# A change to a kernel

A Trainium2 kernel in raw Bass. Each change is traced through the code before it is run; then its result is given, and at the end why.

## The inputs

From the reference program:

~~~python
kernel_name = 'mk_lm_tower_d1_tok_ids256_r4_4ba8a2'
~~~

The reference program's inputs, by name, type and shape:

~~~text
x: int32 [4, 512]
fside_BS_continuous_positions: float32 [4, 512]
L0_tok_emb: float32 [64, 64]
L0_tok_locality_shapes: float32 [64, 4]
L0_tok_w1: float32 [128, 64, 7]
L0_tok_b1: float32 [128]
L0_tok_w2: float32 [64, 128, 5]
L0_tok_b2: float32 [64]
L0_tok_w3: float32 [1, 64, 3]
L0_tok_b3: float32 [1]
L0_tok_multiscale_widths: float32 [4]
L0_tok_scale_weights: float32 [4]
L0_attn_f_in_proj_w: float32 [256, 64]
L0_attn_f_in_proj_b: float32 [256]
L0_attn_f_x_proj_w: float32 [384, 128]
L0_attn_f_x_proj_b: float32 [384]
L0_attn_f_dt_bias: float32 [128]
L0_attn_f_A_log: float32 [128, 16]
L0_attn_f_D_skip: float32 [128]
L0_attn_f_out_proj_w: float32 [64, 128]
L0_attn_f_out_proj_b: float32 [64]
L0_attn_b_in_proj_w: float32 [256, 64]
L0_attn_b_in_proj_b: float32 [256]
L0_attn_b_x_proj_w: float32 [384, 128]
L0_attn_b_x_proj_b: float32 [384]
L0_attn_b_dt_bias: float32 [128]
L0_attn_b_A_log: float32 [128, 16]
L0_attn_b_D_skip: float32 [128]
L0_attn_b_out_proj_w: float32 [64, 128]
L0_attn_b_out_proj_b: float32 [64]
L0_attn_norm_w: float32 [64]
L0_attn_norm_b: float32 [64]
L0_attn_conv_w: float32 [64, 1, 3]
L0_attn_conv_b: float32 [64]
L0_ffn_attention_mask: float32 [8, 1, 1, 1024]
L0_ffn_wr: float32 [64, 1]
L0_ffn_br: float32 [1]
L0_ffn_w1: float32 [64, 256]
L0_ffn_b1: float32 [256]
L0_ffn_w2: float32 [256, 64]
L0_ffn_b2: float32 [64]
~~~

## The kernel

This version passes the check below. Parts that the changes do not touch are left out, as marked.

~~~python
from contextlib import ExitStack
import numpy as np
import concourse.bass as bass
from concourse import mybir
ALU = mybir.AluOpType
ACT = mybir.ActivationFunctionType
F32 = mybir.dt.float32
BF16 = mybir.dt.bfloat16
I32 = mybir.dt.int32
BATCH, SEQ, D = 4, 512, 64
VOCAB = 64
HID = 128
K1, K2, K3 = 7, 5, 3
KD = 3
SCALES = 4
ST = SEQ // 128
TILES = BATCH * ST
DI, HEADS, P_DIM, N_DIM = 128, 8, 16, 16
G = 4
PL = P_DIM // G
FF = 256
CAP = SEQ // 2 - 1
UNITS = 2 * BATCH
# ... lines 24 to 38 stand in the diff
    at, out = 0, {}
    for name, n in parts:
        out[name] = (at, at + n)
        at += n
    return out, at
W128, W128_N = columns(
    [("tok_w1", PAIRS * HID), ("embloc", D + 4), ("tok_w2", K2 * D), ("tok_b1", 1), ("b3", 1), ("widths", SCALES), ("sw", SCALES), ("br", 1),
     ("ffn_w2", 2 * D), ("ffn_b1", 2)]
    + [(f"{d}_{n}", k) for d in "fb" for n, k in
       (("xp_dt", DI), ("xp_B", DI), ("xp_C", DI), ("in_bx", 1), ("in_bz", 1), ("xp_bdt", 1), ("dt_bias", 1),
        ("xp_bB", 1), ("xp_bC", 1), ("D_skip", 1), ("A_log", P_DIM), ("out_w", D))])
W64, W64_N = columns(
# ... lines 51 to 56 stand in the diff
def make_plan():
    plan = {}
    def add(u, slot, name, v):
        plan.setdefault((u, slot), []).append((name, v))
    def steps(v, u, s, *which):
        for k, n in which:
            add(u, s + k, n, v)
    ln1 = ((0, "ln1_center"), (1, "ln1_square"), (2, "ln1_var"), (3, "ln1_rstd"), (4, "ln1_out"))
    front_in = ((0, "in_proj_x"), (1, "in_proj_z"))
# ... lines 66 to 72 left out
           (6, "ffn_rank_sum"), (7, "ffn_mask"), (8, "ffn_up"), (9, "ffn_gelu"), (10, "ffn_down"), (11, "ffn_out"))
    last_ffn = ((0, "ffn_route"), (1, "ffn_route_copy"), (2, "ffn_col"), (3, "ffn_col_copy"), (3, "ffn_up"),
                (3, "ffn_rank"), (4, "ffn_gelu"), (5, "ffn_rank_sum"), (6, "ffn_down"), (6, "ffn_mask"), (7, "ffn_out"))
# ... lines 76 to 83 stand in the diff
        if v >= 1:
            steps(v - 1, v, 5, *(post_f if v - 1 < BATCH else post_b))
        if v + 2 < BATCH:
# ... lines 87 to 93 left out
        if v - 2 >= BATCH:
            steps(v - 2, v, 4, *ffn)
        if v + 2 < UNITS:
            steps(v + 2, v, 14, *front_in)
# ... lines 98 to 107 stand in the diff
                "conv": ["cv"], "ffn_route": ["w"], "ffn_col": ["wc"], "ffn_rank_sum": ["rank"],
                "ffn_up": ["up0", "up1"], "ffn_down": ["y"]}
def number_fills():
    out, k = {}, 0
    for slot in SLOTS:
# ... lines 113 to 118 left out
def build(nc, ids, w64, w128, pos, const, out):
    with ExitStack() as ctx:
        def sb(name, shape, dt=F32):
            return ctx.enter_context(nc.sbuf_tensor(name, shape, dt))
        def sem(name):
            return ctx.enter_context(nc.semaphore(name))
        bank = [ctx.enter_context(nc.psum_tensor(f"bank{i}", [128, 512], F32)) for i in range(8)]
        gathered, ctx_logit, conv_ps, field_ps = bank[0:3], bank[3], bank[4:8], bank[0:2]
        dt_rep, dx_rep, y_ps, shared = bank[0:2], bank[2:4], bank[4:6], bank[6:8]
        ids_sb = sb("ids_sb", [128, BATCH, SEQ], I32)
        w64_sb = sb("w64_sb", [64, W64_N])
        w128_sb = sb("w128_sb", [128, W128_N])
        const_sb = sb("const_sb", [128, C128_N])
        pos_sb = sb("pos_sb", [128, BATCH, SEQ])
        def w64c(name, k=None):
            a, b = W64[name]
            return w64_sb[:, a:b] if k is None else w64_sb[:, a + k:a + k + 1]
        def w128c(name, k=None):
            a, b = W128[name]
            return w128_sb[:, a:b] if k is None else w128_sb[:, a + k:a + k + 1]
        def constc(name):
            a, b = C128[name]
            return const_sb[:, a:b]
        tok_w2 = w128c("tok_w2").rearrange("c (k o) -> c k o", k=K2)
        sel = constc("sel").rearrange("r (l n) -> r l n", l=PL)
        ssum = constc("ssum").rearrange("r (l n) -> r l n", l=PL)
# ... lines 145 to 155 stand in the diff
        inv_w = sb("inv_w", [128, TILES, SCALES])
        neg_half = sb("neg_half", [128, TILES, SCALES])
        amp_exp = sb("amp_exp", [128, TILES])
# ... lines 159 to 162 left out
        neg_b3 = sb("neg_b3", [128, 1])
        ctx_exp = sb("ctx_exp", [128, TILES])
# ... lines 165 to 167 left out
        amps = sb("amps", [128, TILES, SCALES, D])
        hid1 = sb("hid1", [HID, BATCH, SEQ + K2 - 1])
        hid2 = amps[0:D, :, :, :].rearrange("p j s e -> p (j s e)")[:, 0:BATCH * (SEQ + K3 - 1)].rearrange(
            "p (b t) -> p b t", b=BATCH)
        xd = sb("xd", [128, RX, SEQ])
        xd2 = sb("xd2", [128, 2, SEQ])
        nearest = sb("nearest", [128, SCALES, SEQ])
        turn = sb("turn", [128, RT, SCALES, SEQ])
        env = sb("env", [128, RE, SCALES, SEQ])
# ... lines 177 to 183 stand in the diff
        s_pad = sem("s_pad")
        s_gather = sem("s_gather")
        s_ampexp = sem("s_ampexp")
        s_param = sem("s_param")
# ... lines 188 to 192 left out
        s_conv3 = sem("s_conv3")
        s_negb3 = sem("s_negb3")
        s_ctxexp = sem("s_ctxexp")
        s_amps = sem("s_amps")
        s_xd = sem("s_xd")
        s_xd2 = sem("s_xd2")
        s_turn = sem("s_turn")
        s_env = sem("s_env")
        s_sin = sem("s_sin")
        s_wave = sem("s_wave")
        s_field = sem("s_field")
        s_fielddone = sem("s_fielddone")
        s_h1 = sem("s_h1")
# ... lines 206 to 215 left out
        S = {n: sem("s_" + n) for n in names}
        s_stack = [sem(f"s_stack{g}") for g in range(G)]
# ... lines 218 to 221 left out
        s_drive = sem("s_drive")
        s_state = sem("s_state")
        s_hc = sem("s_hc")
        s_ysum = sem("s_ysum")
        arena = [turn[:, i, :, :].rearrange("p s t -> p (s t)") for i in range(RT)]
# ... lines 227 to 261 stand in the diff
        out_bc = sb("out_bc", [D, 1])
        diag = sb("diag", [D, KD, D])
        neg_A = sb("neg_A", [128, 2, P_DIM])
        dt_b = sb("dt_b", [128, 2])
# ... lines 266 to 278 stand in the diff
                    if v >= 1:
                        sp_.wait_ge(s_dtrep, P_DIM * (v - 1) + PL * (g + 1))
                        sp_.wait_ge(s_dxrep, P_DIM * (v - 1) + PL * (g + 1))
# ... lines 282 to 284 left out
            for b in range(BATCH):
                sp_.wait_ge(S["out"], b + 1)
                sp_.dma_start(out[:, b, :], ffin[:, b % 2, :]).then_inc(s_outdma[b % 2], 16)
# ... lines 288 to 290 left out
        def _(pe):
            mm = nc.tensor.matmul
# ... lines 293 to 308 left out
            def conv2(b):
                pe.wait_ge(s_hid1, b + 1)
                for k in range(K2):
                    last = mm(conv_ps[b][0:D, :], tok_w2[:, k, :], hid1[:, b, k:k + SEQ], start=k == 0, stop=k == K2 - 1)
                last.then_inc(s_conv2, 1)
            def conv3(b):
                if b == 0:
                    pe.wait_ge(s_load[1], 16)
                    pe.wait_ge(s_load[3], 16)
                    mm(ctx_logit[0:D, TILES:TILES + 1], centering, w64c("f_out_b"), start=True, stop=True)
                pe.wait_ge(s_hid2, b + 1)
                for t in range(ST):
                    for k in range(K3):
                        last = mm(ctx_logit[:, b * ST + t:b * ST + t + 1],
                                  hid2[:, b, t * 128 + k:t * 128 + k + 128], w64c("w3", k),
                                  start=k == 0, stop=k == K3 - 1)
                last.then_inc(s_conv3, 1)
# ... lines 326 to 344 stand in the diff
                    pe.wait_ge(s_evac[k % 2], k // 2)
                for i, (lhsT, rhs) in enumerate(pairs):
                    last = mm(shared[k % 2][0:rows, 0:rhs.shape[-1]], lhsT, rhs, start=i == 0, stop=i == len(pairs) - 1)
                last.then_inc(s_fill[k % 2], 1)
            def small(name, v):
                d, b = divmod(v, BATCH)
                D_ = "fb"[d]
                if name == "ln1_center":
                    fill("m1", v, D, [(centering, h1[:, b, :])])
                elif name == "conv":
                    pe.wait_ge(S["diag"], 1)
# ... lines 356 to 362 stand in the diff
                        x = xn[:, b, 1:SEQ + 1]
                    else:
                        pe.wait_ge(S["y1n"], b + 1)
# ... lines 366 to 376 left out
                    fill("C", v, 128, [(w128c(D_ + "_xp_C"), xi[:, v % 3, :])])
                elif name == "out_proj":
                    pe.wait_ge(S["gate"], v + 1)
# ... lines 380 to 392 stand in the diff
                elif name == "ffn_col":
                    evacuated(pe, "w", v)
                    k = FILL["wc", v]
                    pe.wait_ge(s_evac[k % 2], k // 2)
                    for t in range(ST):
                        last = nc.tensor.transpose(shared[k % 2][:, t:t + 1], wrow[0:1, 0, t * 128:(t + 1) * 128], constc("one")[0:1, :])
                    last.then_inc(s_fill[k % 2], 1)
                elif name == "ffn_rank_sum":
# ... lines 401 to 403 left out
                    for t in range(ST):
                        mm(shared[k % 2][0:D, :], ones_bf[:, :], bits[t], start=t == 0, stop=False, skip_group_check=True)
                        last = mm(shared[k % 2][0:D, t * 128:(t + 1) * 128], ones_bf[:, :], tie[:, t, :], start=False,
# ... lines 407 to 416 left out
            def replicate(q, c):
                v, p = divmod(c, P_DIM)
                g, l = divmod(p, PL)
# ... lines 420 to 425 stand in the diff
            def sum_n(c):
                v, p = divmod(c, P_DIM)
                g, l = divmod(p, PL)
                if p == 0 and v >= 2:
                    pe.wait_ge(S["gate"], v - 1)
# ... lines 431 to 437 stand in the diff
                    c = u * P_DIM + s
                    if c == 0:
# ... lines 440 to 453 left out
        def _(ve):
            v_ = nc.vector
            chain = [0]
            def link(ins):
                chain[0] += 1
                ins.then_inc(s_dve, 1)
                ve.wait_ge(s_dve, chain[0])
# ... lines 461 to 465 left out
            v_.memset(hid2[:, :, 0:1], 0.0)
            v_.memset(hid2[:, :, SEQ + 1:SEQ + 2], 0.0)
# ... lines 468 to 474 stand in the diff
            v_.tensor_tensor(first_split[:, 2, :], first_rest[:, 0, :], first_split[:, 1, :], ALU.subtract).then_inc(s_first, 1)
            ve.wait_ge(s_load[0], 16)
            ve.wait_ge(s_load[3], 16)
            ve.wait_ge(s_pad, 1)
# ... lines 479 to 483 left out
            for k in range(3):
                n = min(6, TILES - 6 * k)
# ... lines 486 to 497 stand in the diff
            link(v_.tensor_scalar(width[:, :, :], width[:, :, :], 1e-5, None, ALU.add))
            link(v_.reciprocal(inv_w[:, :, :], width[:, :, :]))
            v_.scalar_tensor_tensor(neg_half[:, :, :], inv_w[:, :, :], -0.5, inv_w[:, :, :], ALU.mult, ALU.mult).then_inc(s_param, 1)
            v_.tensor_scalar(neg_b3[:, :], w128c("b3"), -1.0, None, ALU.mult).then_inc(s_negb3, 1)
            for d in range(2):
                last = v_.tensor_tensor(dt_b[:, d:d + 1], w128c("fb"[d] + "_xp_bdt"), w128c("fb"[d] + "_dt_bias"), ALU.add)
            last.then_inc(S["bias"], 1)
            link(v_.tensor_tensor(sw2[:, :], w128c("sw"), w128c("sw"), ALU.mult))
            ve.wait_ge(s_ampexp, 1)
# ... lines 507 to 513 stand in the diff
                link(v_.reciprocal(ctx_sig[:, :], ctx_den[:, :]))
                link(v_.tensor_tensor(ctx_w[:, :, :], over_scales(ctx_sig[:, :]), scale_w[:, :, :], ALU.mult))
                for b in range(BATCH):
# ... lines 517 to 553 stand in the diff
                return shared[k % 2], s_evac[k % 2]
            def small(name, v):
# ... lines 556 to 561 stand in the diff
                elif name == "dt_out":
                    ve.wait_ge(S["sp_parts"], v + 1)
                    if v:
                        ve.wait_ge(S["rest2"], 2 * v)
                        for g in range(G):
                            ve.wait_ge(s_stack[g], 16 * SPLITS * v)
                    link(v_.tensor_tensor(sp2[:, 0, :], sp[:, 2, :], sp2[:, 0, :], ALU.subtract))
                    v_.tensor_tensor(dt[:, 0, :], sp2[:, 0, :], sp[:, 1, :], ALU.add).then_inc(S["dt"], 1)
                elif name == "dtx_out":
                    ve.wait_ge(S["dt"], v + 1)
                    v_.tensor_tensor(dtx[:, 0, :], dt[:, 0, :], xi[:, v % 3, :], ALU.mult).then_inc(S["dtx"], 1)
                elif name == "gate":
                    if v:
                        filled(ve, "o", v - 1)
                    ve.wait_ge(s_ysum, P_DIM * (v + 1))
                    link(v_.scalar_tensor_tensor(gated[:, 0, :], xi[:, v % 3, :], w128c(D_ + "_D_skip"), y_ps[v % 2][:, :],
                                                 ALU.mult, ALU.add))
# ... lines 579 to 585 stand in the diff
                    ve.wait_ge(S["h1c"], b + 1)
                    v_.scalar_tensor_tensor(h1[:, b, :], ps[0:D, ::-1], w64c("b_out_b"), h1[:, b, :], ALU.add, ALU.add)\
# ... lines 588 to 594 stand in the diff
                elif name == "ffn_mask":
                    ps, ev = read("rank", v)
                    v_.scalar_tensor_tensor(mask[:, :], ps[0:D, :], CAP - 0.5, wrow[0:D, 0, :], ALU.is_lt, ALU.mult).then_inc(ev, 1)
                elif name == "ffn_rank":
                    evacuated(ve, "w", v)
                    evacuated(ve, "wc", v)
                    for t in range(ST):
# ... lines 602 to 605 left out
                        last = v_.scalar_tensor_tensor(tie[:, t, :], wrow[:, 0, here], wcol[:, t:t + 1], constc("tri"),
                                                       ALU.is_equal, ALU.mult)
                    last.then_inc(S["rankbits"], 1)
                elif name == "ffn_out":
                    ps, ev = read("y", v)
                    if b >= 2:
                        ve.wait_ge(s_outdma[b % 2], 16 * (b // 2))
                    evacuated(ve, "rank", v)
                    v_.scalar_tensor_tensor(ffin[:, b % 2, :], ps[0:D, :], w64c("ffn_b2"), mask[:, :], ALU.add, ALU.mult)\
                        .then_inc(ev, 1)
            def drive_step(c):
                v = c // P_DIM
# ... lines 618 to 632 stand in the diff
                    c = u * P_DIM + s
                    if c == 0:
# ... lines 635 to 639 left out
        def _(ac):
            act = nc.scalar.activation
            chain = [0]
            def link(ins):
# ... lines 644 to 708 stand in the diff
                return shared[k % 2], s_evac[k % 2]
            def rstd(product, v, out_):
                ps, ev = read(product, v)
                act(out_, ps[0:D, :], ACT.Ln, bias=constc("eps")[0:D, :]).then_inc(ev, 1)
                evacuated(ac, product, v)
            def small(name, v):
                d, b = divmod(v, BATCH)
                D_ = "fb"[d]
                if name == "ln1_square":
# ... lines 718 to 729 stand in the diff
                        ps, ev = read(product, v)
                        act(to[:, v % 3, :], ps[:, :], ACT.Silu, bias=w128c(D_ + bias)).then_inc(ev, 1)
                    nc.scalar.preload_act_table_set("natural_log_exp_and_others")
                elif name == "softplus_arg":
                    ps, ev = read("dt", v)
                    if v:
                        ac.wait_ge(S["dt"], v)
                    act(sp[:, 0, :], ps[:, :], ACT.Abs, bias=dt_b[:, d:d + 1]).then_inc(S["sp_arg"], 1)
                    act(sp[:, 1, :], ps[:, :], ACT.Relu, bias=dt_b[:, d:d + 1]).then_inc(ev, 1)
                elif name == "softplus_log":
# ... lines 740 to 743 left out
                    ps, ev = read("B", v)
# ... lines 745 to 747 left out
                elif name == "C_out":
                    ps, ev = read("C", v)
                    if v >= 2:
                        ac.wait_ge(s_hc, P_DIM * (v - 1))
                    act(Ct[:, v % 2, :], ps[:, :], ACT.Identity, bias=w128c(D_ + "_xp_bC")).then_inc(ev, 1)
                elif name == "conv_out":
                    ps, ev = read("cv", v)
                    act(hacc[:, b, :], ps[0:D, :], ACT.Copy).then_inc(ev, 1)
                elif name == "ln2_square":
# ... lines 757 to 781 stand in the diff
                        evacuated(ac, "rank", v - 1)
                    act(wrow[:, 0, :], ps[:, :], ACT.Identity, bias=w128c("br")).then_inc(ev, 1)
                elif name == "conv_gelu":
                    evacuated(ac, "cv", BATCH - 1)
                    act(hacc[:, :, :], hacc[:, :, :], ACT.Gelu, bias=w64c("conv_b")).then_inc(S["cgelu"], 1)
                    nc.scalar.preload_act_table_set("natural_log_exp_and_others")
                elif name == "ffn_gelu":
                    if b:
                        filled(ac, "y", v - 1)
                    for i in range(2):
                        ps, ev = read(f"up{i}", v)
                        act(ffh[:, i, :], ps[:, :], ACT.Gelu_apprx_tanh, bias=w128c("ffn_b1", i)).then_inc(ev, 1)
                    nc.scalar.preload_act_table_set("natural_log_exp_and_others")
            def decay_step(c):
                d, p = c // P_DIM // BATCH, c % P_DIM
                ac.wait_ge(s_dtrep, c + 1)
# ... lines 798 to 804 stand in the diff
                    c = u * P_DIM + s
                    if c == 0:
                        for k in range(LEAD_DECAY):
                            decay_step(k)
                    if c + LEAD_DECAY < UNITS * P_DIM:
                        decay_step(c + LEAD_DECAY)
# ... lines 811 to 825 stand in the diff
                    upper = cut(1)[:, q, :].bitcast(BF16).rearrange("p (t w) -> p t w", w=2)[:, :, 1]
                    tt(rest[:, q, :], cut(1)[:, q, :], upper, ALU.subtract).then_inc(S["rest"], 1)
                    po.wait_ge(S["rest"], 2 * v + q + 1)
                    upper = rest[:, q, :].bitcast(BF16).rearrange("p (t w) -> p t w", w=2)[:, :, 1]
                    tt(rest2[:, q, :], rest[:, q, :], upper, ALU.subtract).then_inc(S["rest2"], 1)
                elif name == "conv_add":
                    po.wait_ge(S["cgelu"], 1)
                    tt(h1[:, v, :], h1[:, v, :], hacc[:, v, :], ALU.add).then_inc(S["h1c"], 1)
                elif name == "residual":
                    po.wait_ge(S["xn3"], b + 1)
                    tt(h1[:, b, :], h1[:, b, :], xn[:, b, 1:SEQ + 1], ALU.add).then_inc(S["hx"], 1)
                elif name == "ffn_out":
                    evacuated(po, "y", v)
                    po.wait_ge(S["hx"], b + 1)
                    tt(ffin[:, b % 2, :], ffin[:, b % 2, :], h1[:, b, :], ALU.add).then_inc(S["out"], 1)
            def read_out(c):
                v = c // P_DIM
                if c % P_DIM == 0:
                    evacuated(po, "C", v)
                po.wait_ge(s_state, c + 1)
# ... lines 846 to 852 stand in the diff
                    read_out(u * P_DIM + s)
def constants():
# ... lines 855 to 864 left out
    c["place"] = np.tile(line.reshape(ST, 128).T, (1, BATCH))
# ... lines 866 to 928 left out
~~~

## The check

Each version is built for the chip and then run in the instruction-level simulator with its race detector on. The run must end, and the outputs must be finite and agree with the reference within bounds. A version can fail by a data race, a semaphore race, a deadlock, NaN or inf, wrong values, a read of memory that it has not written, or a refusal by the build. The simulator fills memory that was never written with NaN and refuses most reads of bytes that still belong to an earlier tile. The race detector takes semaphore waits and drains, with what follows from them, as order. Queue order serves between TensorE's matmuls and transposes, except in the row-tile case below; on another engine it does not order a compute instruction's write after an earlier compute instruction's read, whatever the distance. It also counts as data races, when nothing orders them, two engines on one PSUM bank and 32-partition quadrant, reads included; two matmuls from different row tiles of one tiling mode into one bank and quadrant; and two Pool instructions in which different Q7 cores both read or both write the same 16 partitions, the cores being counted from each operand's start partition. A wait on an engine's compute instruction covers its earlier compute instructions. Most reads of SBUF or PSUM bytes last written under another tensor's name are refused, padding included.

## Change 1, to the kernel above

~~~diff
--- before.py
+++ after.py
@@ -24,15 +24,16 @@
 LN_EPS = 1e-5
 ROUND = 1.5 * 2.0 ** 23
 TWO_PI = 6.283185
-RE = 8
-RT = 4
+RE = 6
+RT = 6
 RX = 3
+SLOTS_PER_TILE = 5
 SPLITS = 3
 PAIRS = (K1 + 1) // 2
-RC = 4
-RD = 6
-RS = 6
-RH = 7
+RC = 6
+RD = 8
+RS = 8
+RH = 8
 LEAD_DT, LEAD_DECAY = 3, 2
 LAG = 5
 def columns(parts):
@@ -51,6 +52,7 @@
     [("w3", K3), ("b2", 1), ("norm_w", 1), ("norm_b", 1),
      ("conv_w", KD), ("conv_b", 1), ("ffn_w1", FF), ("wr", 128), ("ffn_b2", 1)]
     + [(f"{d}_{n}", k) for d in "fb" for n, k in (("in_wx", DI), ("in_wz", DI), ("out_b", 1))])
+FIRST = PAIRS * HID + D + 4
 C128, C128_N = columns(
     [("sel", PL * 128), ("ssum", PL * 32), ("tri", 128), ("place", TILES), ("eps", 1), ("one", 1), ("mean", D), ("centering", D),
      ("eye", D), ("vocab", 1)])
@@ -76,8 +78,8 @@
     steps(0, -1, 0, *ln1)
     steps(0, -1, 5, *front_in)
     steps(0, -1, 7, *front)
-    steps(1, -1, 9, *ln1)
-    steps(1, -1, 14, *front_in)
+    steps(1, -1, 13, *ln1)
+    steps(1, -1, 18, *front_in)
     for v in range(UNITS):
         if v + 1 < UNITS:
             steps(v + 1, v, 0, *front)
@@ -98,10 +100,18 @@
     steps(UNITS - 2, UNITS, 0, *ffn)
     steps(UNITS - 1, UNITS, 0, *post_b)
     steps(UNITS - 1, UNITS, 9, *last_ffn)
-    slots = [(-1, s) for s in range(16)] + [(u, s) for u in range(UNITS) for s in range(P_DIM)]
+    slots = [(-1, s) for s in range(ST * SLOTS_PER_TILE)] + [(u, s) for u in range(UNITS) for s in range(P_DIM)]
     slots += [(UNITS, s) for s in range(32)]
     return plan, slots
 PLAN, SLOTS = make_plan()
+CORE_SLOTS = [slot for slot in SLOTS if slot[0] >= 0]
+def early_steps(j, ahead):
+    batch = range(TILES - ST, TILES)
+    groups = [k for k in batch if min(max(k + ahead, 0), TILES - 1) == j]
+    return [step for k in groups for s in range(SLOTS_PER_TILE)
+            for step in PLAN.get((-1, (k - batch[0]) * SLOTS_PER_TILE + s), [])]
+AHEAD_PE, AHEAD_ACT, AHEAD_POOL, AHEAD_DVE = -1, 1, 1, 2
+AMPS_AT = 7
 SHARED_FILLS = {"ln1_center": ["m1"], "ln1_var": ["v1"], "in_proj_x": ["xi"], "in_proj_z": ["z"], "x_proj_dt": ["dt"],
                 "x_proj_B": ["B"],
                 "x_proj_C": ["C"], "out_proj": ["o"], "ln2_var": ["v2"], "ln3_center": ["m3"], "ln3_var": ["v3"],
@@ -145,11 +155,12 @@
         mean64 = constc("mean")[0:D, :]
         centering = constc("centering")[0:D, :]
         hot = sb("hot", [128, BATCH, SEQ + K1 - 1], BF16)
-        first = w128_sb[:, 0:PAIRS * HID + D + 4]
-        first_rest = sb("first_rest", [128, 2, PAIRS * HID + D + 4])
-        first_split = sb("first_split", [128, SPLITS, PAIRS * HID + D + 4], BF16)
+        first = w128_sb[:, 0:FIRST]
+        first_rest = sb("first_rest", [128, 2, FIRST])
+        first_split = sb("first_split", [128, SPLITS, FIRST], BF16)
         loc = sb("loc", [128, TILES, D + 4])
         center = sb("center", [128, TILES])
+        neg_center = sb("neg_center", [128, TILES])
         absw = sb("absw", [128, TILES])
         phase = sb("phase", [128, TILES])
         width = sb("width", [128, TILES, SCALES])
@@ -177,7 +188,7 @@
         h1 = sb("h1", [D, BATCH, SEQ])
         xn = sb("xn", [D, BATCH, SEQ + 2])
         y1n = ids_sb[0:D, :, :].bitcast(F32)
-        s_load = [sem(f"s_load{i}") for i in range(5)]
+        s_load = [sem(f"s_load{i}") for i in range(6)]
         s_hot = sem("s_hot")
         s_first = sem("s_first")
         s_firsthi = sem("s_firsthi")
@@ -227,35 +238,31 @@
         arena += [env[:, i, :, :].rearrange("p s t -> p (s t)") for i in range(RE)]
         def cut(i, rows=128):
             return arena[i][0:rows, :].rearrange("p (a t) -> p a t", t=SEQ)
-        xi = cut(8)[:, 1:4]
-        zs = cut(0)[:, 0:3]
-        dt = cut(1)[:, 0:1]
-        dtx = cut(1)[:, 1:2]
-        rest = cut(1)[:, 2:4]
-        rest2 = nearest[:, 0:2, :]
+        xi, sp2 = cut(RT + RE - 2)[:, 0:3], cut(RT + RE - 2)[:, 3:4]
+        zs, gated = cut(RT + RE - 1)[:, 0:3], cut(RT + RE - 1)[:, 3:4]
+        dt, dtx, rest = (cut(RT - 2)[:, i:i + n] for i, n in ((0, 1), (1, 1), (2, 2)))
+        sp = cut(RT - 1)[:, 0:3]
+        hot_f = hot[:, :, :].rearrange("p b t -> p (b t)").bitcast(F32)
+        ln1_x, ln1_sq, ln1_r = hot_f[0:D, 0:SEQ], hot_f[0:D, SEQ:2 * SEQ], cut(RT - 1, D)[:, 3, :]
+        Bt, Ct = hid1[:, 0:2, 0:SEQ], hid1[:, 2:4, 0:SEQ]
+        rest2 = first_rest[:, :, 0:SEQ]
         stack = amps[:, :, :, :].rearrange("p j s e -> p (j s e)").rearrange("p (q g t) -> p q g t", q=2, g=G)
         stack_hi = amps[:, :, :, :].rearrange("p j s e -> p (j s e)").bitcast(BF16).rearrange(
             "p (q g t w) -> p q g t w", q=2, g=G, w=2)[:, :, :, :, 1]
-        Bt = cut(2)[:, 0:2]
-        Ct = cut(2)[:, 2:4]
-        decay = [cut(3)[:, i, :] for i in range(4)] + [nearest[:, i, :] for i in (2, 3)]
-        drive = cut(4)
-        state = [cut(5)[:, i, :] for i in range(4)] + [xd2[:, i, :] for i in range(2)]
-        hc = [cut(6)[:, i, :] for i in range(4)] + [xd[:, i, :] for i in range(RX)]
-        gated = cut(7)[:, 0:1]
-        sp = cut(7)[:, 1:4]
-        sp2 = cut(8)[:, 0:1]
-        ln_a = cut(9, D)
-        ln_b = cut(10, D)
-        hacc = cut(11, D)
+        pool_ = [cut(i)[:, k, :] for i in (*range(RT - 2), *range(RT, RT + RE - 2)) for k in range(4)]
+        hacc = cut(RT + RE - 3, D)
+        pool_ = pool_[:-4]
+        ln_a, ln_b = (cut(RT + RE - 4, D)[:, 2 * i:2 * i + 2] for i in range(2))
+        pool_ = pool_[:-4] + [nearest[:, i, :] for i in range(4)] + [xd[:, i, :] for i in range(RX)] + [xd2[:, i, :] for i in range(2)]
+        decay, drive, state, hc = ([pool_.pop(0) for _ in range(n)] for n in (RD, RC, RS, RH))
         wrow = pos_sb[:, 0:1, :]
         bits = [hot[:, t, 0:SEQ] for t in range(ST)]
         tie = sb("tie", [128, ST, 128], BF16)
         ones_bf = sb("ones_bf", [128, D], BF16)
         wcol = sb("wcol", [128, ST])
         ffh = pos_sb[:, 1:3, :]
-        ffin = hid1[0:D, :, 0:SEQ]
-        mask = hid1[0:D, 2, 0:SEQ]
+        ffin = hacc[:, 0:2, :]
+        mask = hacc[:, 2, :]
         sel_bf = sb("sel_bf", [128, PL, 128], BF16)
         out_wc = sb("out_wc", [128, D])
         out_wsum = sb("out_wsum", [128, 1])
@@ -266,13 +273,14 @@
         block = ctx.enter_context(nc.Block())
         @block.sync
         def _(sp_):
-            sp_.dma_start(w128_sb[:, :], w128).then_inc(s_load[2], 16)
+            sp_.dma_start(first, w128[:, 0:FIRST]).then_inc(s_load[5], 16)
             sp_.dma_start(const_sb[:, :], const).then_inc(s_load[3], 16)
             sp_.dma_start(ids_sb[:, :, :], ids).then_inc(s_load[0], 16)
+            sp_.dma_start(w128_sb[:, FIRST:], w128[:, FIRST:]).then_inc(s_load[2], 16)
             sp_.dma_start(w64_sb[:, :], w64).then_inc(s_load[1], 16)
             sp_.dma_start(pos_sb[:, :, :], pos).then_inc(s_load[4], 16)
             sources = (cut(1)[:, 0:2], cut(1)[:, 2:4], rest2)
-            sp_.wait_ge(S["sel"], 2)
+            sp_.wait_ge(s_field, TILES)
             for v in range(UNITS):
                 sp_.wait_ge(S["rest2"], 2 * v + 2)
                 for g in range(G):
@@ -326,19 +334,6 @@
             for conv in (conv1, conv2, conv3):
                 for b in range(BATCH):
                     conv(b)
-            for j in range(TILES):
-                b, t = divmod(j, ST)
-                if t == 0:
-                    pe.wait_ge(s_amps, b + 1)
-                    if b >= 2:
-                        pe.wait_ge(s_h1, b - 1)
-                pe.wait_ge(s_wave, j + 1)
-                for s in range(SCALES):
-                    last = mm(field_ps[b % 2][0:D, :], amps[:, j, s, :], env[:, j % RE, s, :],
-                              start=t == 0 and s == 0, stop=t == ST - 1 and s == SCALES - 1)
-                last.then_inc(s_field, 1)
-            pe.wait_ge(s_h1, BATCH)
-            pe.wait_ge(S["sel"], 2)
             def fill(product, v, rows, pairs):
                 k = FILL[product, v]
                 if k >= 2:
@@ -356,7 +351,7 @@
                     fill("cv", v, D, [(diag[:, k, :], xn[:, b, k:k + SEQ]) for k in range(KD)])
                 elif name == "ln1_var":
                     evacuated(pe, "m1", v)
-                    fill("v1", v, D, [(mean64, ln_b[:, 0, :])])
+                    fill("v1", v, D, [(mean64, ln1_sq)])
                 elif name in ("in_proj_x", "in_proj_z"):
                     if d == 0:
                         pe.wait_ge(S["xn"], b + 1)
@@ -380,13 +375,13 @@
                     fill("o", v, D, [(w128c("b_out_w") if d else out_wc[:, :], gated[:, 0, :])])
                 elif name == "ln2_var":
                     evacuated(pe, "o", v)
-                    fill("v2", v, D, [(mean64, ln_b[:, 1, :])])
+                    fill("v2", v, D, [(mean64, ln_b[:, 0, :])])
                 elif name == "ln3_center":
                     evacuated(pe, "o", v)
                     fill("m3", v, D, [(centering, h1[:, b, :])])
                 elif name == "ln3_var":
                     evacuated(pe, "m3", v)
-                    fill("v3", v, D, [(mean64, ln_b[:, 1, :])])
+                    fill("v3", v, D, [(mean64, ln_b[:, 0, :])])
                 elif name == "ffn_route":
                     pe.wait_ge(S["xn3"], b + 1)
                     fill("w", v, 128, [(w64c("wr"), xn[:, b, 1:SEQ + 1])])
@@ -420,6 +415,8 @@
                 rep, made, used = ((dt_rep, s_dtrep, s_decay), (dx_rep, s_dxrep, s_drive))[q]
                 if l == 0:
                     pe.wait_ge(s_stack[g], 16 * SPLITS * (v + 1))
+                    if v == 0:
+                        pe.wait_ge(S["sel"], g + 2)
                 if c >= 2:
                     pe.wait_ge(used, c - 1)
                 mm(rep[c % 2][:, :], sel_bf[:, l, :], stack_hi[:, q, g, :], start=True, stop=True).then_inc(made, 1)
@@ -431,7 +428,21 @@
                 pe.wait_ge(s_hc, c + 1)
                 mm(y_ps[v % 2][32 * g:32 * g + 32, :], ssum[:, l, :], hc[c % RH], start=l == 0, stop=l == PL - 1,
                    tile_position=(0, 32 * g)).then_inc(s_ysum, 1)
-            for u, s in SLOTS:
+            for j in range(TILES):
+                b, t = divmod(j, ST)
+                if t == 0:
+                    pe.wait_ge(s_amps, b + 1)
+                    if b >= 2:
+                        pe.wait_ge(s_h1, b - 1)
+                pe.wait_ge(s_wave, j + 1)
+                for s in range(SCALES):
+                    last = mm(field_ps[b % 2][0:D, :], amps[:, j, s, :], env[:, j % RE, s, :],
+                              start=t == 0 and s == 0, stop=t == ST - 1 and s == SCALES - 1)
+                last.then_inc(s_field, 1)
+                for name, v in early_steps(j, AHEAD_PE):
+                    small(name, v)
+            pe.wait_ge(s_h1, BATCH)
+            for u, s in CORE_SLOTS:
                 for name, v in PLAN.get((u, s), []):
                     small(name, v)
                 if 0 <= u < UNITS:
@@ -468,7 +479,7 @@
             v_.memset(xn[:, :, 0:1], 0.0)
             v_.memset(ones_bf[:, :], 1.0)
             v_.memset(xn[:, :, SEQ + 1:SEQ + 2], 0.0).then_inc(s_pad, 1)
-            ve.wait_ge(s_load[2], 16)
+            ve.wait_ge(s_load[5], 16)
             ve.wait_ge(s_firsthi, 1)
             link(v_.tensor_tensor(first_rest[:, 0, :], first, first_split[:, 0, :], ALU.subtract))
             link(v_.tensor_copy(first_split[:, 1, :], first_rest[:, 0, :]))
@@ -486,12 +497,14 @@
                 ve.wait_ge(s_gather, 6 * k + n)
                 last = v_.tensor_copy(loc[:, 6 * k:6 * k + n, :], gathered[k][:, 0:n * (D + 4)].rearrange("p (j e) -> p j e", j=n))
             link(last)
+            ve.wait_ge(s_load[2], 16)
             def over_scales(a):
                 return a.unsqueeze(2).to_broadcast([128, TILES, SCALES])
             def over_tiles(a):
                 return a.unsqueeze(1).to_broadcast([128, TILES, SCALES])
             lshift, lwidth, lamp, lphase = (loc[:, :, D + k] for k in range(4))
-            v_.scalar_tensor_tensor(center[:, :], lshift, 0.05, constc("place"), ALU.mult, ALU.add)
+            link(v_.scalar_tensor_tensor(center[:, :], lshift, 0.05, constc("place"), ALU.mult, ALU.add))
+            v_.tensor_scalar(neg_center[:, :], center[:, :], -1.0, None, ALU.mult)
             v_.tensor_scalar(phase[:, :], lphase, 0.5, 0.25, ALU.mult, ALU.add)
             link(v_.scalar_tensor_tensor(absw[:, :], lwidth, -1.0, lwidth, ALU.mult, ALU.max))
             link(v_.tensor_tensor(width[:, :, :], over_scales(absw[:, :]), over_tiles(w128c("widths")), ALU.mult))
@@ -507,7 +520,15 @@
             link(v_.tensor_scalar(amp_den[:, :], amp_exp[:, :], 1.0, None, ALU.add))
             link(v_.reciprocal(amp_scale[:, :], amp_den[:, :]))
             link(v_.tensor_tensor(scale_w[:, :, :], over_scales(amp_scale[:, :]), over_tiles(sw2[:, :]), ALU.mult))
-            ve.wait_ge(s_load[4], 16)
+            v_.memset(sel_bf[SPLITS * 32:128, :, :], 0.0)
+            v_.tensor_copy(sel_bf[0:SPLITS * 32, :, :], sel[0:SPLITS * 32, :, :]).then_inc(S["sel"], 1)
+            ve.wait_ge(s_load[1], 16)
+            link(v_.tensor_reduce(out_wsum[:, :], w128c("f_out_w"), mybir.AxisListType.X, ALU.add))
+            link(v_.tensor_scalar(out_wsum[:, :], out_wsum[:, :], -1.0 / D, None, ALU.mult))
+            v_.tensor_scalar(out_wc[:, :], w128c("f_out_w"), out_wsum[:, :], None, ALU.add).then_inc(S["outwc"], 1)
+            for k in range(KD):
+                last = v_.tensor_scalar(diag[:, k, :], constc("eye")[0:D, :], w64c("conv_w", k), None, ALU.mult)
+            last.then_inc(S["diag"], 1)
             def amplitudes():
                 ve.wait_ge(s_ctxexp, 1)
                 link(v_.tensor_scalar(ctx_den[:, :], ctx_exp[:, :], 1.0, None, ALU.add))
@@ -517,37 +538,6 @@
                     js = slice(b * ST, (b + 1) * ST)
                     v_.tensor_tensor(amps[:, js, :, :], loc[:, js, 0:D].unsqueeze(2).to_broadcast([128, ST, SCALES, D]),
                                      ctx_w[:, js, :].unsqueeze(3).to_broadcast([128, ST, SCALES, D]), ALU.mult).then_inc(s_amps, 1)
-            for j in range(TILES):
-                b = j // ST
-                if j >= RX:
-                    ve.wait_ge(s_xd2, j - RX + 1)
-                if j >= RT:
-                    ve.wait_ge(s_wave, j - RT + 1)
-                v_.tensor_scalar(xd[:, j % RX, :], pos_sb[:, b, :], center[:, j:j + 1], None, ALU.subtract).then_inc(s_xd, 1)
-                ve.wait_ge(s_xd, j + 1)
-                for s in range(SCALES):
-                    last = v_.tensor_scalar(turn[:, j % RT, s, :], xd[:, j % RX, :], inv_w[:, j, s:s + 1], phase[:, j:j + 1],
-                                            ALU.mult, ALU.add)
-                link(last)
-                link(v_.tensor_scalar(nearest[:, :, :], turn[:, j % RT, :, :], ROUND, -ROUND, ALU.add, ALU.add))
-                v_.tensor_tensor(turn[:, j % RT, :, :], turn[:, j % RT, :, :], nearest[:, :, :], ALU.subtract).then_inc(s_turn, 1)
-                ve.wait_ge(s_turn, j + 1)
-                if j == RT:
-                    amplitudes()
-            ve.wait_ge(s_field, TILES)
-            ve.wait_ge(s_sin, TILES)
-            for tile in decay:
-                last = v_.memset(tile[:, 0:1], 0.0)
-            last.then_inc(S["A"], 1)
-            v_.memset(stack[SPLITS * 32:128, :, :, :], 0.0).then_inc(S["sel"], 1)
-            v_.memset(sel_bf[SPLITS * 32:128, :, :], 0.0)
-            v_.tensor_copy(sel_bf[0:SPLITS * 32, :, :], sel[0:SPLITS * 32, :, :]).then_inc(S["sel"], 1)
-            link(v_.tensor_reduce(out_wsum[:, :], w128c("f_out_w"), mybir.AxisListType.X, ALU.add))
-            link(v_.tensor_scalar(out_wsum[:, :], out_wsum[:, :], -1.0 / D, None, ALU.mult))
-            v_.tensor_scalar(out_wc[:, :], w128c("f_out_w"), out_wsum[:, :], None, ALU.add).then_inc(S["outwc"], 1)
-            for k in range(KD):
-                last = v_.tensor_scalar(diag[:, k, :], constc("eye")[0:D, :], w64c("conv_w", k), None, ALU.mult)
-            last.then_inc(S["diag"], 1)
             def read(product, v):
                 k = FILL[product, v]
                 filled(ve, product, v)
@@ -556,6 +546,9 @@
                 d, b = divmod(v, BATCH)
                 D_ = "fb"[d]
                 if name == "dt_log1p":
+                    if v == 0:
+                        ve.wait_ge(s_field, ST * (BATCH - 1))
+                        ve.wait_ge(s_wave, ST * (BATCH - 1))
                     ve.wait_ge(S["sp_abs"], v + 1)
                     link(v_.tensor_scalar(sp2[:, 0, :], sp[:, 0, :], 1.0, -1.0, ALU.add, ALU.add))
                     link(v_.tensor_tensor(sp2[:, 0, :], sp2[:, 0, :], sp[:, 0, :], ALU.subtract))
@@ -579,7 +572,7 @@
                     v_.tensor_tensor(gated[:, 0, :], gated[:, 0, :], zs[:, v % 3, :], ALU.mult).then_inc(S["gate"], 1)
                 elif name == "ln2_scale":
                     ve.wait_ge(S["rstd2"], b + 1)
-                    v_.scalar_tensor_tensor(ln_b[:, 1, :], ln_a[:, 1, :], w64c("norm_w"), ln_b[:, 3, :], ALU.mult, ALU.mult)\
+                    v_.scalar_tensor_tensor(ln_b[:, 0, :], ln_a[:, 0, :], w64c("norm_w"), ln_b[:, 1, :], ALU.mult, ALU.mult)\
                         .then_inc(S["sc2"], 1)
                 elif name == "h2":
                     ps, ev = read("o", v)
@@ -588,7 +581,7 @@
                         .then_inc(ev, 1)
                 elif name == "ln3_out":
                     ve.wait_ge(S["rstd3"], b + 1)
-                    v_.tensor_tensor(xn[:, b, 1:SEQ + 1], ln_a[:, 2, :], ln_b[:, 3, :], ALU.mult).then_inc(S["xn3"], 1)
+                    v_.tensor_tensor(xn[:, b, 1:SEQ + 1], ln_a[:, 1, :], ln_b[:, 1, :], ALU.mult).then_inc(S["xn3"], 1)
                 elif name == "ffn_col_copy":
                     ps, ev = read("wc", v)
                     v_.tensor_copy(wcol[:, :], ps[:, 0:ST]).then_inc(ev, 1)
@@ -618,15 +611,39 @@
                 if c % P_DIM == 0:
                     evacuated(ve, "B", v)
                 ve.wait_ge(s_dxrep, c + 1)
-                v_.tensor_tensor(drive[:, c % RC, :], dx_rep[c % 2][:, :], Bt[:, v % 2, :], ALU.mult).then_inc(s_drive, 1)
+                v_.tensor_tensor(drive[c % RC], dx_rep[c % 2][:, :], Bt[:, v % 2, :], ALU.mult).then_inc(s_drive, 1)
             def scan_step(c):
                 ve.wait_ge(s_decay, c + 1)
                 ve.wait_ge(s_drive, c + 1)
                 if c >= RS:
                     ve.wait_ge(s_hc, c - RS + 1)
-                v_.tensor_tensor_scan(state[c % RS], decay[c % RD], drive[:, c % RC, :], 0.0,
+                v_.tensor_tensor_scan(state[c % RS], decay[c % RD], drive[c % RC], 0.0,
                                       ALU.mult, ALU.add).then_inc(s_state, 1)
-            for u, s in SLOTS:
+            ve.wait_ge(s_load[4], 16)
+            for j in range(TILES):
+                b = j // ST
+                if j >= RX:
+                    ve.wait_ge(s_turn, j - RX + 1)
+                if j >= RT:
+                    ve.wait_ge(s_wave, j - RT + 1)
+                v_.tensor_scalar(xd[:, j % RX, :], pos_sb[:, b, :], center[:, j:j + 1], None, ALU.subtract).then_inc(s_xd, 1)
+                ve.wait_ge(s_xd, j + 1)
+                for s in range(SCALES):
+                    last = v_.tensor_scalar(turn[:, j % RT, s, :], xd[:, j % RX, :], inv_w[:, j, s:s + 1], phase[:, j:j + 1],
+                                            ALU.mult, ALU.add)
+                link(last)
+                link(v_.tensor_scalar(nearest[:, :, :], turn[:, j % RT, :, :], ROUND, -ROUND, ALU.add, ALU.add))
+                v_.tensor_tensor(turn[:, j % RT, :, :], turn[:, j % RT, :, :], nearest[:, :, :], ALU.subtract).then_inc(s_turn, 1)
+                ve.wait_ge(s_turn, j + 1)
+                if j == AMPS_AT:
+                    amplitudes()
+                for name, v in early_steps(j, AHEAD_DVE):
+                    small(name, v)
+            ve.wait_ge(s_field, TILES)
+            for tile in decay:
+                last = v_.memset(tile[:, 0:1], 0.0)
+            last.then_inc(S["A"], 1)
+            for u, s in CORE_SLOTS:
                 for name, v in PLAN.get((u, s), []):
                     small(name, v)
                 if 0 <= u < UNITS:
@@ -644,65 +661,38 @@
                 chain[0] += 1
                 ins.then_inc(s_act, 1)
                 ac.wait_ge(s_act, chain[0])
+            ac.wait_ge(s_load[5], 16)
+            act(first_split[:, 0, :], first, ACT.Copy).then_inc(s_firsthi, 1)
+            ac.wait_ge(s_param, 1)
+            act(amp_exp[:, :], loc[:, :, D + 2], ACT.Exp, scale=-1.0).then_inc(s_ampexp, 1)
             ac.wait_ge(s_load[2], 16)
-            act(first_split[:, 0, :], first, ACT.Copy).then_inc(s_firsthi, 1)
-            ac.wait_ge(s_load[3], 16)
             for d in range(2):
                 last = act(neg_A[:, d, :], w128c("fb"[d] + "_A_log"), ACT.Exp)
             link(last)
             link(act(neg_A[:, :, :], neg_A[:, :, :], ACT.Copy, scale=-1.0))
-            ac.wait_ge(s_param, 1)
-            act(amp_exp[:, :], loc[:, :, D + 2], ACT.Exp, scale=-1.0).then_inc(s_ampexp, 1)
-            ac.wait_ge(s_negb3, 1)
+            ac.wait_ge(s_load[4], 16)
             def hidden1(b):
                 ac.wait_ge(s_conv1, b + 1)
                 act(hid1[:, b, 2:2 + SEQ], conv_ps[b][:, :], ACT.Gelu, bias=w128c("tok_b1")).then_inc(s_hid1, 1)
             def hidden2(b):
                 ac.wait_ge(s_conv2, b + 1)
                 act(hid2[:, b, 1:1 + SEQ], conv_ps[b][0:D, :], ACT.Gelu, bias=w64c("b2")).then_inc(s_hid2, 1)
-            def envelopes(b):
-                for j in range(b * ST, (b + 1) * ST):
-                    ac.wait_ge(s_xd, j + 1)
-                    if j >= 2:
-                        ac.wait_ge(s_env, j - 1)
-                    act(xd2[:, j % 2, :], xd[:, j % RX, :], ACT.Square).then_inc(s_xd2, 1)
-                    ac.wait_ge(s_xd2, j + 1)
-                    if j >= RE:
-                        ac.wait_ge(s_field, j - RE + 1)
-                    for s in range(SCALES):
-                        last = act(env[:, j % RE, s, :], xd2[:, j % 2, :], ACT.Exp, scale=neg_half[:, j, s:s + 1])
-                    last.then_inc(s_env, 1)
-            def waves(b):
-                for j in range(b * ST, (b + 1) * ST):
-                    ac.wait_ge(s_turn, j + 1)
-                    act(turn[:, j % RT, :, :], turn[:, j % RT, :, :], ACT.Sin, scale=TWO_PI).then_inc(s_sin, 1)
+            def envelope(j):
+                if j >= 2:
+                    ac.wait_ge(s_env, j - 1)
+                act(xd2[:, j % 2, :], pos_sb[:, j // ST, :], ACT.Square, bias=neg_center[:, j:j + 1]).then_inc(s_xd2, 1)
+                ac.wait_ge(s_xd2, j + 1)
+                if j >= RE:
+                    ac.wait_ge(s_field, j - RE + 1)
+                for s in range(SCALES):
+                    last = act(env[:, j % RE, s, :], xd2[:, j % 2, :], ACT.Exp, scale=neg_half[:, j, s:s + 1])
+                last.then_inc(s_env, 1)
+            def wave(j):
+                ac.wait_ge(s_turn, j + 1)
+                act(turn[:, j % RT, :, :], turn[:, j % RT, :, :], ACT.Sin, scale=TWO_PI).then_inc(s_sin, 1)
             def field_out(b):
                 ac.wait_ge(s_field, ST * (b + 1))
                 act(h1[:, b, :], field_ps[b % 2][0:D, :], ACT.Copy).then_inc(s_h1, 1)
-            envelopes(0)
-            for b in range(BATCH):
-                hidden1(b)
-            waves(0)
-            ac.wait_ge(s_load[1], 16)
-            for b in range(BATCH):
-                hidden2(b)
-            ac.wait_ge(s_conv3, BATCH)
-            act(ctx_exp[:, :], ctx_logit[:, 0:TILES], ACT.Exp, bias=neg_b3[:, :], scale=-1.0).then_inc(s_ctxexp, 1)
-            envelopes(1)
-            waves(1)
-            envelopes(2)
-            field_out(0)
-            waves(2)
-            envelopes(3)
-            field_out(1)
-            waves(3)
-            nc.scalar.preload_act_table_set("natural_log_exp_and_others")
-            field_out(2)
-            field_out(3)
-            act(out_bc[:, :], ctx_logit[0:D, TILES:TILES + 1], ACT.Copy).then_inc(S["outbc"], 1)
-            ac.wait_ge(S["outbc"], 1)
-            ac.wait_ge(S["A"], 1)
-            ac.wait_ge(S["bias"], 1)
             def read(product, v):
                 k = FILL[product, v]
                 filled(ac, product, v)
@@ -718,12 +708,16 @@
                     ps, ev = read("m1", v)
                     if b:
                         ac.wait_ge(S["xn"], b)
-                    act(ln_a[:, 0, :], ps[0:D, :], ACT.Copy)
-                    act(ln_b[:, 0, :], ps[0:D, :], ACT.Square).then_inc(ev, 1)
+                    act(ln1_x, ps[0:D, :], ACT.Copy)
+                    act(ln1_sq, ps[0:D, :], ACT.Square).then_inc(ev, 1)
                 elif name == "ln1_rstd":
-                    rstd("v1", v, ln_b[:, 2, :])
-                    act(ln_b[:, 2, :], ln_b[:, 2, :], ACT.Exp, scale=-0.5).then_inc(S["rstd1"], 1)
+                    if v == 0:
+                        ac.wait_ge(s_wave, ST * (BATCH - 1))
+                    rstd("v1", v, ln1_r)
+                    act(ln1_r, ln1_r, ACT.Exp, scale=-0.5).then_inc(S["rstd1"], 1)
                 elif name == "silu":
+                    if v == 0:
+                        ac.wait_ge(s_field, ST * (BATCH - 1))
                     if v >= 3:
                         ac.wait_ge(S["gate"], v - 2)
                     for product, bias, to in (("xi", "_in_bx", xi), ("z", "_in_bz", zs)):
@@ -757,25 +751,25 @@
                     ps, ev = read("o", v)
                     if b:
                         ac.wait_ge(S["sc2"], b)
-                    act(ln_a[:, 1, :], ps[0:D, :], ACT.Identity, bias=out_bc[:, :])
-                    act(ln_b[:, 1, :], ps[0:D, :], ACT.Square, bias=out_bc[:, :]).then_inc(ev, 1)
+                    act(ln_a[:, 0, :], ps[0:D, :], ACT.Identity, bias=out_bc[:, :])
+                    act(ln_b[:, 0, :], ps[0:D, :], ACT.Square, bias=out_bc[:, :]).then_inc(ev, 1)
                 elif name == "ln2_rstd":
-                    rstd("v2", v, ln_b[:, 3, :])
-                    act(ln_b[:, 3, :], ln_b[:, 3, :], ACT.Exp, scale=-0.5).then_inc(S["rstd2"], 1)
+                    rstd("v2", v, ln_b[:, 1, :])
+                    act(ln_b[:, 1, :], ln_b[:, 1, :], ACT.Exp, scale=-0.5).then_inc(S["rstd2"], 1)
                 elif name == "ln2_out":
                     ac.wait_ge(S["sc2"], b + 1)
-                    act(y1n[:, b, ::-1], ln_b[:, 1, :], ACT.Identity, bias=w64c("norm_b")).then_inc(S["y1n"], 1)
+                    act(y1n[:, b, ::-1], ln_b[:, 0, :], ACT.Identity, bias=w64c("norm_b")).then_inc(S["y1n"], 1)
                 elif name == "ln3_square":
                     ps, ev = read("m3", v)
                     if b:
                         ac.wait_ge(S["xn3"], b)
-                    act(ln_a[:, 2, :], ps[0:D, :], ACT.Copy)
-                    act(ln_b[:, 1, :], ps[0:D, :], ACT.Square).then_inc(ev, 1)
+                    act(ln_a[:, 1, :], ps[0:D, :], ACT.Copy)
+                    act(ln_b[:, 0, :], ps[0:D, :], ACT.Square).then_inc(ev, 1)
                 elif name == "ln3_rstd":
                     if b:
                         ac.wait_ge(S["xn3"], b)
-                    rstd("v3", v, ln_b[:, 3, :])
-                    act(ln_b[:, 3, :], ln_b[:, 3, :], ACT.Exp, scale=-0.5).then_inc(S["rstd3"], 1)
+                    rstd("v3", v, ln_b[:, 1, :])
+                    act(ln_b[:, 1, :], ln_b[:, 1, :], ACT.Exp, scale=-0.5).then_inc(S["rstd3"], 1)
                 elif name == "ffn_route_copy":
                     ps, ev = read("w", v)
                     if b:
@@ -798,7 +792,37 @@
                 if c >= RD:
                     ac.wait_ge(s_state, c - RD + 1)
                 act(decay[c % RD][:, 1:], dt_rep[c % 2][:, 1:], ACT.Exp, scale=neg_A[:, d, p:p + 1]).then_inc(s_decay, 1)
-            for u, s in SLOTS:
+            def tiles(step, b):
+                for j in range(b * ST, (b + 1) * ST):
+                    step(j)
+            for b in range(BATCH):
+                hidden1(b)
+            tiles(envelope, 0)
+            tiles(wave, 0)
+            ac.wait_ge(s_load[1], 16)
+            for b in range(BATCH):
+                hidden2(b)
+            tiles(envelope, 1)
+            ac.wait_ge(s_conv3, BATCH)
+            ac.wait_ge(s_negb3, 1)
+            act(ctx_exp[:, :], ctx_logit[:, 0:TILES], ACT.Exp, bias=neg_b3[:, :], scale=-1.0).then_inc(s_ctxexp, 1)
+            act(out_bc[:, :], ctx_logit[0:D, TILES:TILES + 1], ACT.Copy).then_inc(S["outbc"], 1)
+            tiles(wave, 1)
+            for b in range(2, BATCH):
+                tiles(envelope, b)
+                field_out(b - 2)
+                if b < BATCH - 1:
+                    tiles(wave, b)
+            for j in range(TILES - ST, TILES):
+                wave(j)
+                if j == TILES - ST:
+                    field_out(BATCH - 2)
+                for name, v in early_steps(j, AHEAD_ACT):
+                    small(name, v)
+            field_out(BATCH - 1)
+            ac.wait_ge(S["A"], 1)
+            ac.wait_ge(S["bias"], 1)
+            for u, s in CORE_SLOTS:
                 for name, v in PLAN.get((u, s), []):
                     small(name, v)
                 if 0 <= u < UNITS:
@@ -811,15 +835,11 @@
         @block.gpsimd
         def _(po):
             tt = nc.gpsimd.tensor_tensor
-            for j in range(TILES):
-                po.wait_ge(s_env, j + 1)
-                po.wait_ge(s_sin, j + 1)
-                tt(env[:, j % RE, :, :], env[:, j % RE, :, :], turn[:, j % RT, :, :], ALU.mult).then_inc(s_wave, 1)
             def small(name, v):
                 d, b = divmod(v, BATCH)
                 if name == "ln1_out":
                     po.wait_ge(S["rstd1"], b + 1)
-                    tt(xn[:, b, 1:SEQ + 1], ln_a[:, 0, :], ln_b[:, 2, :], ALU.mult).then_inc(S["xn"], 1)
+                    tt(xn[:, b, 1:SEQ + 1], ln1_x, ln1_r, ALU.mult).then_inc(S["xn"], 1)
                 elif name in ("dt_parts", "dtx_parts"):
                     q = int(name == "dtx_parts")
                     po.wait_ge(S["dtx" if q else "dt"], v + 1)
@@ -846,7 +866,16 @@
                 if c >= RH:
                     po.wait_ge(s_ysum, c - RH + 1)
                 tt(hc[c % RH], state[c % RS], Ct[:, v % 2, :], ALU.mult).then_inc(s_hc, 1)
-            for u, s in SLOTS:
+            for j in range(TILES):
+                po.wait_ge(s_env, j + 1)
+                po.wait_ge(s_sin, j + 1)
+                tt(env[:, j % RE, :, :], env[:, j % RE, :, :], turn[:, j % RT, :, :], ALU.mult).then_inc(s_wave, 1)
+                for name, v in early_steps(j, AHEAD_POOL):
+                    small(name, v)
+            po.wait_ge(s_field, TILES)
+            for g in range(G):
+                nc.gpsimd.memset(stack[SPLITS * 32:128, :, g, :], 0.0).then_inc(S["sel"], 1)
+            for u, s in CORE_SLOTS:
                 for name, v in PLAN.get((u, s), []):
                     small(name, v)
                 if 0 <= u < UNITS:
~~~

### Trace

1. Hunks in order.
- Constants: RE 8→6, RT 4→6, RC 6, RD 8, RS 8, RH 8, SLOTS_PER_TILE 5.
- `FIRST` splits the w128 load.
- Plan: v=1's ln1 moves to slot 13 and its in_proj to 18, with 20 lead slots. New `early_steps`.
- Buffers: new `neg_center`, `s_load[5]`.
- Aliases: xi, zs, dt, dtx, rest, sp, ln1_*, Bt, Ct, rest2, ring pools, hacc, ffin and mask all move.
- SP: two w128 DMAs; start gate becomes `s_field` 16.
- PE, DVE, ACT, Pool: the lead-in tile loops now run `early_steps`, and the core loops use CORE_SLOTS.
- DVE: setup moved earlier; xd waits `s_turn`; decay memset after the loop.
- ACT: envelope from pos with a bias.
- Pool: memset of stack rows 96 to 127.

2. Loads. `first` is w128 columns 0:FIRST on `s_load[5]`, the rest is on `s_load[2]`. ACT's Copy and DVE's subtraction wait `s_load[5]`; neg_A waits `s_load[2]`, and DVE waits it before `widths`. `neg_center` is written before `neg_half`, whose `s_param` ACT waits, so its bias read is covered. ACT waits `s_load[4]` before reading pos. Loads are in order.

3. Arena map with RT=6, RE=6: cut(0..5) are turn slots 0..5 and cut(6..11) are env slots 0..5. xi and sp2 sit in cut(10), zs and gated in cut(11), dt/dtx/rest in cut(4), sp in cut(5). hacc is cut(9), ln_a and ln_b are cut(8). The pool holds cut(0..3) and cut(6..7), 24 rows, plus nearest 4, xd 3, xd2 2: 33. Rings take 8+6+8+8=30, so none runs out. decay[0..3] are cut(0) and decay[4..7] are cut(1).

4. Do the early aliases collide with live tiles? Tiles 12..15 use slots 0..3 of both rings, so slots 4 and 5 are last used by tiles 10 and 11. `silu` waits `s_field` 12, `ln1_rstd` waits `s_wave` 12, `dt_log1p` waits both. cut(4), cut(5), cut(10) and cut(11) are free by then.

5. Does the early interleave deadlock? PE runs groups 12..15 at j=11..14. Group 15 holds in_proj_x for v=1 (slot 18), which needs `S["xn"]` 2. Pool's ln1_out for v=1 is slot 17, run at j=15 after `s_env` 16 and `s_sin` 16. Envelope 15 needs `s_field` 10, and DVE tile 15 needs `s_wave` 10; neither needs field tile 15. ACT's ln1 steps for v=1 come at j=15 after wave 15. No cycle appears in the printed part; left-out plan lines hide the other steps.

6. Does every user of dt follow it to cut(4)? DVE writes `dt[:, 0, :]` and `dtx[:, 0, :]`, now turn slot 4, rows 0 and 1. Pool still has `upper = cut(1)[:, q, :].bitcast(BF16)` and `tt(rest[:, q, :], cut(1)[:, q, :], upper, ALU.subtract)`. SP still has `sources = (cut(1)[:, 0:2], cut(1)[:, 2:4], rest2)`. Before the change dt, dtx and rest were cut(1) itself. Now cut(1) is turn slot 1, holding the sine of tile 13, and afterwards decay[4..7]. These three lines are stale.

7. Consequence in values: for v=0 the split takes its residue from sine data, and the stack receives sine rows in place of dt and dtx. PE's `replicate` reads `stack_hi`, so decay and drive come from the wrong numbers. Negative sine values times negative A give decays above 1, so growth in the scan is possible too. Output cannot agree with the reference.

8. Is there an earlier failure by ordering? DVE after its tile loop does `ve.wait_ge(s_field, TILES)` and `for tile in decay: last = v_.memset(tile[:, 0:1], 0.0)`, which writes column 0 of cut(1) rows 0..3. Pool's dt_parts for v=0 reads cut(1) row 0, and dtx_parts row 1. If they sit before slot 17, PE's tile 15 follows `S["xn"]` 2, which covers them, so these reads may be ordered.

9. SP next: its waits are `s_field` 16, then `S["rest2"]` 2 for v=0. Then the DMAs read the sources (their lines are left out, but the list has no other evident use). `s_field` 16 releases SP and DVE alike; rest2 comes from Pool before the memset. SP has no printed wait on `S["A"]`. The memset of decay[4..7] column 0 and the DMA reads of cut(1) rows 0..3 are therefore unordered: a write against a read of the same bytes.

10. The same region goes on colliding. ACT writes decay[4] at c=4 after `s_dtrep` 5, which needs only `s_stack[1]`; groups 2 and 3 may still be reading. For v=1 Pool waits `S["dt"]` 2 and reads cut(1)[:, q, :], while ACT cycles `decay[c % RD]` through slots 4..7 and DVE's scan reads them. ACT waits `s_dtrep` and `s_state`, neither of which comes from Pool's read of cut(1) for v=1. In the passing code cut(1) was no ring row, so no wait was needed there. This pair is unordered however the v=0 ones fall.

11. Remaining places, briefly. rest2 is `first_rest[:, :, 0:SEQ]`, whose width is FIRST = 4·128+68 = 580, enough for 512. hot_f spans 4·518/2 = 1036 floats, enough for 1024. Bt and Ct use hid1 after conv2 has read it. The Pool stack memset raises `S["sel"]` to g+2 and PE waits `g + 2`; DVE contributes the first increment, before `s_amps`, so the count is sound. The memset covers partitions 96 to 127 and comes after `s_field` 16, when amps is dead.

12. Weighing: the stale cut(1) in SP and Pool is certain. It makes values wrong on every schedule, but those are only compared at the end, while decay[4..7] sharing those bytes gives unordered accesses during the run, first the DVE memset against SP's DMA reads, then ACT's decay writes against Pool's v=1 read. The forecast is a data race met first, with wrong values behind it.

Verdict before the run: it fails with a data race (chance of passing: 3 in 100).

### Result

The version deadlocked.

~~~text
DeadlockException: Deadlock detected!
simulate(): machine quiescent with 18 timeline(s) still parked — deadlock:
  core 0 I-1837: parked on SemWait { wait: SyncWait { sync_type: semaphore, id: 120, ant_name: Some("s_ctxexp"), wait_mode: sem_ge_imm, wait_value: Some(1), wait_reg: None }, receive_overhead_ns: 7 }
  core 0 I-3084: parked on SemWait { wait: SyncWait { sync_type: semaphore, id: 128, ant_name: Some("s_field"), wait_mode: sem_ge_imm, wait_value: Some(1), wait_reg: None }, receive_overhead_ns: 8 }
[cut]
~~~

## Trying a fix

The two printed lines close a circle; the other parked timelines are cut. I-1837 wants `s_ctxexp` 1, a wait that only DVE's `amplitudes()` makes. I-3084 wants `s_field` 1, which in ACT's `envelope(j)` is `j - RE + 1` at j=6 with `RE = 6`. ACT runs `tiles(envelope, 1)` before the `ctx_exp` activation. `s_field` 1 needs PE's first field tile, that tile needs `s_amps` 1, and `amplitudes()` needs `ctx_exp`. The change set this off by moving the activation behind envelopes 4 to 7 while shrinking the ring. A repair must issue `ctx_exp` before envelope 6; restoring `RE = 8` would give up the new buffer layout. Behind this stands the fault of step 6: the stale `cut(1)` in SP's `sources` and Pool's two lines, which must follow dt, dtx and rest to `cut(RT - 2)`.

~~~diff
--- before.py
+++ after.py
@@ -280,5 +280,5 @@
             sp_.dma_start(w64_sb[:, :], w64).then_inc(s_load[1], 16)
             sp_.dma_start(pos_sb[:, :, :], pos).then_inc(s_load[4], 16)
-            sources = (cut(1)[:, 0:2], cut(1)[:, 2:4], rest2)
+            sources = (cut(RT - 2)[:, 0:2], cut(RT - 2)[:, 2:4], rest2)
             sp_.wait_ge(s_field, TILES)
             for v in range(UNITS):
@@ -803,9 +803,9 @@
             for b in range(BATCH):
                 hidden2(b)
-            tiles(envelope, 1)
             ac.wait_ge(s_conv3, BATCH)
             ac.wait_ge(s_negb3, 1)
             act(ctx_exp[:, :], ctx_logit[:, 0:TILES], ACT.Exp, bias=neg_b3[:, :], scale=-1.0).then_inc(s_ctxexp, 1)
             act(out_bc[:, :], ctx_logit[0:D, TILES:TILES + 1], ACT.Copy).then_inc(S["outbc"], 1)
+            tiles(envelope, 1)
             tiles(wave, 1)
             for b in range(2, BATCH):
@@ -844,6 +844,6 @@
                     q = int(name == "dtx_parts")
                     po.wait_ge(S["dtx" if q else "dt"], v + 1)
-                    upper = cut(1)[:, q, :].bitcast(BF16).rearrange("p (t w) -> p t w", w=2)[:, :, 1]
-                    tt(rest[:, q, :], cut(1)[:, q, :], upper, ALU.subtract).then_inc(S["rest"], 1)
+                    upper = cut(RT - 2)[:, q, :].bitcast(BF16).rearrange("p (t w) -> p t w", w=2)[:, :, 1]
+                    tt(rest[:, q, :], cut(RT - 2)[:, q, :], upper, ALU.subtract).then_inc(S["rest"], 1)
                     po.wait_ge(S["rest"], 2 * v + q + 1)
                     upper = rest[:, q, :].bitcast(BF16).rearrange("p (t w) -> p t w", w=2)[:, :, 1]
~~~

`ctx_exp` then needs only conv3 and `neg_b3`. DVE reaches j=7 with `s_wave` 2, which waves 0 to 3 supply, so `s_amps` rises and envelopes 6 and 7 get `s_field` 1 and 2. Later envelopes ask for at most `s_field` 10 with waves 0 to 11 issued. The split and SP's DMAs read the real dt and dtx. The risk lies in left-out plan slots and waits, where an early step could still race or park; a pass is likelier than not. Chance of passing: 80 in 100.

The patched version failed with a data race.

~~~text
RaceCondition: Serialization hazard (Pool instruction with Q7 core 0 writing SBUF partitions 96-111 then Pool instruction with Q7 core 6 writing SBUF partitions 96-111): the earlier instruction is Pool instruction #31 and engine Pool is only synchronized with Pool instructions through #28 when the current instruction issues; two Q7 cores both reading, or both writing, the same 16 SBUF partitions at the same time can corrupt data and hang the Pool engine (seen on trn2 hardware). Make the Pool engine wait for the earlier instruction's completion before it issues the current one.
Earlier instruction:
I-3943 :  PL Memset out=[dt.float32@amps_set+394752:[[4096, 32], [2048, 2], [1, 512]]] mode=Const constant=0  update:S[s_sel]++1
Current instruction:
[cut]
~~~

### A second try, on top of the first

The run shows that the deadlock is gone and that another fault, which it hid, now shows. I-3943 is Pool instruction #31: offset 394752 is 96 × 4096 + 3 × 512, so it is the `memset` of stack rows 96 to 127 for g=3, and g=0 is #28. Its Q7 cores count from partition 96, so core 0 writes 96-111. The current instruction is cut; it writes them with core 6, as a 128-partition one starting at 0 does, likely `read_out(0)`. Its order comes through PE's `pe.wait_ge(S["sel"], g + 2)`, which for group 0 counts only DVE's increment and #28. The change's Pool memset set this off. Pool must wait until all G memsets have completed: one wait for `G + 1` after the loop covers every later Pool write. No other printed Pool instruction starts at partition 96.

~~~diff
--- before.py
+++ after.py
@@ -876,4 +876,5 @@
             for g in range(G):
                 nc.gpsimd.memset(stack[SPLITS * 32:128, :, g, :], 0.0).then_inc(S["sel"], 1)
+            po.wait_ge(S["sel"], G + 1)
             for u, s in CORE_SLOTS:
                 for name, v in PLAN.get((u, s), []):
~~~

`S["sel"]` gets one increment from DVE's setup, before the amplitudes, and four from Pool, so 5 is reached and the wait cannot park. Once it passes, all four memsets have completed before any core-loop Pool instruction issues. On the entry side, `s_field` 16 covers the last wave, and the run passed the memsets themselves without complaint. The remaining risk is a race later in the ring rows or in left-out waits, which this stop hid. Chance of passing: 82 in 100.

The patched version passed the check.

The pass confirms that the wait on `S["sel"]` orders the Q7 cores; the patched version was not run on a chip. The two patches together cure the faults named here, but the `cut(RT - 2)` lines had no run of their own. It gives up the overlap of envelopes 4 and 5 with ACT's wait for conv3, and Pool now waits for its memsets. `read_out(0)` as the current instruction was a guess.

## Why change 1 failed

The deciding rule comes from the code: a wait cannot end when its increment depends on one that the same engine issues later in its stream. The kernel before the change issued the `ctx_exp` activation before `envelopes(1)`, and with `RE = 8` no tile below 8 waited on `s_field`.

A chip would hang too: engines have their own instruction streams and meet only through semaphores, and the Trainium skill's page on debugging hangs lists unsatisfiable semaphore waits as a cause.

The second fault has its own rule, in the check: two Pool instructions in which different Q7 cores both read or both write the same 16 partitions must be ordered; the Trainium skill's GPSIMD Engine Reference says that consecutive Pool instructions are no barrier between Q7 cores, so the order has to come from a wait or an explicit drain. Before the change DVE cleared these stack rows, so no Pool instruction had cores counted from partition 96.

The trace in hindsight. Step 5 went wrong. It asked about deadlock only for tiles 12 to 15 and closed with "No cycle appears in the printed part". It took for granted that `s_field` would ever start. The first tile with j at least `RE`, tile 6, was never run by hand.

Step 12's "met first" and the verdict of a data race fall with it: the run parks before any core step.

The stale `cut(1)` that step 6 found is a real further fault in the printed lines. The patched version removes it, but no run showed it by itself.

Step 11 passed the Pool memset by counting `S["sel"]` and by its place after `s_field` 16, without asking which Q7 cores write. Starting at partition 96, it puts cores 0 and 1 on partitions that cores 6 and 7 serve in a full-height Pool instruction. The first patch left this out as well, and its run stopped there.

To carry over. When a ring shrinks or a block moves within an in-order stream, run the first iteration whose reuse wait becomes active and follow its increment back through every engine, checking that no link is issued later in the waiting stream. When work moves to Pool, count the Q7 cores from its start partition as well.
